# A change to a kernel

A Trainium2 kernel in Tile for eight cores. Each change is traced through the code before it is run; then its result is given, and at the end why.

## The inputs

From the reference program:

~~~python
kernel_name = 'mk_adj_preln_d2_adj_r2_f35004'
~~~

The reference program's inputs, by name, type and shape, before any split over the cores:

~~~text
x: bfloat16 [128, 64, 384]
adj: bfloat16 [128, 64, 64]
L0_gnn_Wl: bfloat16 [2, 384, 384]
L0_gnn_bl: bfloat16 [2, 384]
L0_gnn_Ws: bfloat16 [2, 384, 384]
L0_gnn_bs: bfloat16 [2, 384]
L0_gnn_Wr: bfloat16 [2, 384, 384]
L0_gnn_br: bfloat16 [2, 384]
L0_gnn_ln_w: bfloat16 [2, 384]
L0_gnn_ln_b: bfloat16 [2, 384]
L1_gnn_W_left: bfloat16 [384, 384]
L1_gnn_b_left: bfloat16 [384]
L1_gnn_W_self: bfloat16 [384, 384]
L1_gnn_b_self: bfloat16 [384]
L1_gnn_W_right: bfloat16 [384, 384]
L1_gnn_b_right: bfloat16 [384]
L1_gnn_gamma: bfloat16 [384]
L1_gnn_beta: bfloat16 [384]
~~~

## The kernel

This version passes the check below.

~~~python
import concourse.bass as bass
import concourse.tile as tile
from concourse import mybir
from concourse.kernels.custom_comms.operand import get_peer_info
from concourse.libnrt import PhysicalAddress
from concourse.replica_groups import logical_to_physical_core_id
F32 = mybir.dt.float32
BF16 = mybir.dt.bfloat16
ALU = mybir.AluOpType
ACTF = mybir.ActivationFunctionType
AX = mybir.AxisListType
ENG = mybir.EngineType
P = 128
D = 384
S = 64
NT = 8
GT = 2
NG = NT // GT
DE = D + 2
HW = 392
DS = D // 8
SCALE = float(1.0 / (384.0 ** 0.5))
EA, EB = 1.0073184967041016e-05, 1.6808509826660156e-05
def input_shard_spec():
    c = ("core_a", "core_b", "hbm")
    return {
        "x": (c, None, None),
        "adj": (c, None, None),
        "L1_gnn_W_left": (None, c),
        "L1_gnn_W_self": (None, c),
        "L1_gnn_W_right": (None, c),
    }
def bidx(l, k):
    return k * 2 + l if l < 2 else 6 + k
def kernel(tc, ins, outs):
    nc = tc.nc
    x, adj, out = ins["x"], ins["adj"], outs[0]
    w0src = [ins["L0_gnn_Wl"], ins["L0_gnn_Ws"], ins["L0_gnn_Wr"]]
    w2src = [ins["L1_gnn_W_left"], ins["L1_gnn_W_self"], ins["L1_gnn_W_right"]]
    pid = nc.sync.partition_id()
    with (
        tc.sbuf_pool(name="const", bufs=1) as cst,
        tc.sbuf_pool(name="work", bufs=2) as wk,
        tc.psum_pool(name="pproj", bufs=3) as pproj,
        tc.psum_pool(name="pctx", bufs=1) as pctx,
        tc.psum_pool(name="pu", bufs=1) as pu,
        tc.psum_pool(name="ptr", bufs=2) as ptr,
    ):
        xv = x[:].flatten_outer_dims().rearrange("(t p) d -> p t d", p=P)
        x0 = cst.tile([P, GT, D], BF16, name="x0")
        xr = cst.tile([P, NT - GT, D], BF16, name="xr")
        xt = [x0] + [xr[:, GT * (g - 1) : GT * g, :] for g in range(1, NG)]
        nc.sync.dma_start(out=x0[:], in_=xv[:, 0:GT, :])
        wn = {}
        def load_w(k):
            w_ = cst.tile([P, 3, D], BF16, name=f"wn{k}")
            nc.sync.dma_start(out=w_[:], in_=w0src[k][0].rearrange("(c p) d -> p c d", p=P))
            wn[k] = w_
        wsl = cst.tile([P, 2, 3, 3, DS], BF16, name="wsl")
        def load_rows(t_, r, src):
            nc.sync.dma_start(out=t_[r : r + src.shape[0], :], in_=src)
        adjn = cst.tile([S, 16, S], BF16, name="adjn")
        ident = cst.tile([P, P], BF16, name="ident")
        tri = cst.tile([P, 3, S], BF16, name="tri")
        bA = cst.tile([P, D], BF16, name="bA")
        bB = cst.tile([P, D], BF16, name="bB")
        nc.vector.memset(ident[:], 1.0)
        nc.vector.memset(tri[:], 1.0)
        nc.vector.memset(bA[:], 0.0)
        nc.vector.memset(bB[:], 0.0)
        load_w(1)
        load_w(0)
        for r, nm in ((0, "L0_gnn_bl"), (2, "L0_gnn_bs"), (4, "L0_gnn_br")):
            load_rows(bA, r, ins[nm][:, :])
        load_w(2)
        nc.sync.dma_start(out=adjn[:], in_=adj.rearrange("g i j -> i g j"))
        nc.sync.dma_start(out=xr[:], in_=xv[:, GT:NT, :])
        for k in (1, 0, 2):
            nc.sync.dma_start(
                out=wsl[:, 0, k], in_=w0src[k][1, :, bass.ds(pid * DS, DS)].rearrange("(c p) d -> p c d", p=P)
            )
        for k in (1, 0, 2):
            nc.sync.dma_start(out=wsl[:, 1, k], in_=w2src[k][:, :].rearrange("(c p) d -> p c d", p=P))
        for r, nm in ((3, "L0_gnn_ln_w"), (5, "L0_gnn_ln_b")):
            load_rows(bB, r, ins[nm][:, :])
        for r, nm in ((0, "L1_gnn_b_left"), (1, "L1_gnn_b_self"), (2, "L1_gnn_b_right")):
            load_rows(bB, r, ins[nm][:].unsqueeze(0))
        gbc = {}
        for nm, src in (
            ("g1", ins["L0_gnn_ln_w"][1]),
            ("b1", ins["L0_gnn_ln_b"][1]),
            ("g2", ins["L1_gnn_gamma"][:]),
            ("b2", ins["L1_gnn_beta"][:]),
        ):
            t_ = cst.tile([P, D], BF16, name=f"bc_{nm}")
            nc.sync.dma_start(out=t_[:], in_=src.partition_broadcast(P))
            gbc[nm] = t_
        every = [cst.tile([P, 8, GT * D], BF16, name=f"every{g}") for g in range(NG)]
        mine = [cst.tile([P, GT, D], BF16, name=f"mine{g}") for g in range(NG)]
        x2p = [cst.tile([P, GT, D], BF16, name=f"x2p{g}") for g in range(NG)]
        istk = cst.tile([P, S], BF16, name="istk")
        bdneg = cst.tile([P, P], BF16, name="bdneg")
        epsz = cst.tile([P, 2], BF16, name="epsz")
        mean1 = cst.tile([P, 1], BF16, name="mean1")
        nhalf = cst.tile([P, GT], F32, name="nhalf")
        H = [cst.tile([P, GT, 3, HW], BF16, name=f"H{i}") for i in range(2)]
        adjp = cst.tile([S, NG, 2, 2, S], BF16, name="adjp")
        wT = [cst.tile([P, 3, 3, D], BF16, name=f"wT{l}") for l in range(3)]
        wsh = [cst.tile([DS, 3, D], BF16, name=f"wsh{l}") for l in range(2)]
        bbc = {l: cst.tile([P, 3, D], BF16, name=f"bb{l}") for l in range(3)}
        bAc = cst.tile([P, D], BF16, name="bAc")
        bBc = cst.tile([P, D], BF16, name="bBc")
        gf = cst.tile([P, 3, 8], F32, name="gf")
        M3 = {a: [cst.tile([P, GT, 3, S], BF16, name=f"M3{a}{g}") for g in range(NG)] for a in "NP"}
        aT = {a: cst.tile([P, NT, S], BF16, name=f"aT{a}") for a in "NP"}
        def consts_first():
            nc.vector.memset(mean1[:], 1.0)
            nc.vector.memset(nhalf[:], -0.5)
            nc.gpsimd.affine_select(
                out=ident[:], in_=ident[:], pattern=[[-1, P]], compare_op=ALU.is_equal,
                fill=0.0, base=0, channel_multiplier=1,
            )
            for h in range(2):
                sl = slice(h * S, (h + 1) * S)
                nc.gpsimd.affine_select(
                    out=tri[sl, 0, :], in_=tri[sl, 0, :], pattern=[[-1, S]], compare_op=ALU.is_gt,
                    fill=0.0, base=0, channel_multiplier=1,
                )
                nc.gpsimd.affine_select(
                    out=tri[sl, 2, :], in_=tri[sl, 2, :], pattern=[[1, S]], compare_op=ALU.is_gt,
                    fill=0.0, base=0, channel_multiplier=-1,
                )
            nc.vector.memset(bdneg[:], 0.0)
            for h in range(2):
                sl = slice(h * S, (h + 1) * S)
                nc.vector.memset(bdneg[sl, sl], -1.0)
            nc.vector.memset(epsz[:, 0:1], 1e-10 * EA)
            nc.vector.memset(epsz[:, 1:2], 1e-10 * EB)
            for h_ in H:
                nc.vector.memset(h_[:, :, :, D : D + 1], EA)
                nc.vector.memset(h_[:, :, :, D + 1 : D + 2], EB)
            nc.vector.tensor_tensor(out=istk[:], in0=ident[:, 0:S], in1=ident[:, S:P], op=ALU.add)
            nc.vector.tensor_copy(tri[:, 1, :], istk[:])
        def rstd_of(v, n):
            r = wk.tile([P, n], F32, tag="rstd", bufs=4, name="rstd")
            nc.gpsimd.tensor_tensor(out=r[:], in0=v, in1=nhalf[:, 0:n], op=ALU.pow)
            return r
        nrm = {}
        done = set()
        def ln_chain(key, src, at=0, on_dve=False):
            d = {}
            def stats(t):
                if t == 0:
                    d["st"] = wk.tile([P, GT, 6], F32, tag="bnst", bufs=3, name="bnst")
                    d["mv"] = wk.tile([P, GT, 2], F32, tag="mv", bufs=4, name="mv")
                nc.vector.bn_stats(out=d["st"][:, t, :], in_=src[:, t, :])
            def finish():
                for t in range(GT):
                    nc.vector.bn_aggr(out=d["mv"][:, t, :], in_=d["st"][:, t, :])
                v = wk.tile([P, GT], F32, tag="v", bufs=3, name="v")
                nc.vector.tensor_scalar(out=v[:], in0=d["mv"][:, :, 1], scalar1=1e-5, scalar2=None, op0=ALU.add)
                d["r"] = rstd_of(v[:], GT)
                d["nm"] = wk.tile([P, GT], F32, tag="nm", bufs=3, name="nm")
                nrm[key] = wk.tile([P, GT, D], BF16, tag="nrm", bufs=6, name="nrm")
            def norm_dve():
                for t in range(GT):
                    nc.vector.tensor_scalar(
                        out=nrm[key][:, t, :], in0=src[:, t, :], scalar1=d["mv"][:, t, 0:1], scalar2=d["r"][:, t : t + 1],
                        op0=ALU.subtract, op1=ALU.mult,
                    )
                done.add(key)
            def shift():
                nc.vector.scalar_tensor_tensor(
                    out=d["nm"][:], in0=d["mv"][:, :, 0], scalar=-1.0, in1=d["r"][:], op0=ALU.mult, op1=ALU.mult
                )
            def norm_act():
                for t in range(GT):
                    nc.scalar.activation(
                        out=nrm[key][:, t, :], in_=src[:, t, :], func=ACTF.Identity,
                        scale=d["r"][:, t : t + 1], bias=d["nm"][:, t : t + 1],
                    )
                done.add(key)
            head = [("V", at, 0.47, lambda: stats(0)), ("V", at, 0.47, lambda: stats(1)), ("V", at, 0.25, finish)]
            if on_dve:
                return head + [("V", at, 0.6, norm_dve)]
            return head + [("V", at, 0.07, shift), ("A", at, 0.83, norm_act)]
        def transpose_relu(n_, affine):
            hT = wk.tile([P, GT, 3, P], BF16, tag="hT", bufs=3, name="hT")
            for t in range(GT):
                tp = ptr.tile([P, 3, P], BF16, tag="tr", name="tr")
                for c in range(3):
                    nc.tensor.transpose(tp[:, c, :], n_[:, t, c::3], ident[:])
                if affine:
                    for c in range(3):
                        nc.scalar.activation(
                            out=hT[:, t, c, :], in_=tp[:, c], func=ACTF.Relu, bias=gf[:, c, 5:6], scale=gf[:, c, 3:4],
                        )
                else:
                    nc.scalar.activation(out=hT[:, t], in_=tp[:], func=ACTF.Relu)
            return hT
        def prep_units(k, on_act):
            d = {}
            def mean():
                mps = ptr.tile([P, 3], F32, tag="tr", name="wmean")
                for c in range(3):
                    for e in range(3):
                        nc.tensor.matmul(
                            mps[:, c : c + 1], lhsT=wn[k][:, e, c::3], rhs=mean1[:],
                            start=(c == 0 and e == 0), stop=(e == 2), skip_group_check=True,
                        )
                d["m"] = wk.tile([P, 3], F32, tag="wms", bufs=3, name="wms")
                if on_act:
                    nc.scalar.mul(d["m"][:], mps[:], -1.0 / D)
                else:
                    nc.vector.tensor_scalar(out=d["m"][:], in0=mps[:], scalar1=-1.0 / D, scalar2=None, op0=ALU.mult)
            def unit(c):
                if c == 0:
                    mean()
                tp = ptr.tile([P, D], BF16, tag="tr", name="wtr")
                for e in range(3):
                    nc.tensor.transpose(tp[:, e * P : (e + 1) * P], wn[k][:, e, c::3], ident[:])
                m_ = d["m"][:, c : c + 1]
                if on_act:
                    nc.scalar.activation(out=wT[0][:, c, k, :], in_=tp[:], func=ACTF.Identity, bias=m_)
                else:
                    nc.vector.tensor_scalar(out=wT[0][:, c, k, :], in0=tp[:], scalar1=m_, scalar2=None, op0=ALU.add)
            return [lambda c=c: unit(c) for c in range(3)]
        def prep_share(l):
            mps = ptr.tile([DS, 3], F32, tag="tr", name="smean")
            for k in range(3):
                for e in range(3):
                    nc.tensor.matmul(
                        mps[:, k : k + 1], lhsT=wsl[:, l, k, e, :], rhs=mean1[:],
                        start=(k == 0 and e == 0), stop=(e == 2), skip_group_check=True,
                    )
            m_ = wk.tile([DS, 3], F32, tag="wms", bufs=3, name="sms")
            nc.vector.tensor_scalar(out=m_[:], in0=mps[:], scalar1=-1.0 / D, scalar2=None, op0=ALU.mult)
            for k in range(3):
                tp = ptr.tile([DS, D], BF16, tag="tr", name="str")
                for e in range(3):
                    nc.tensor.transpose(tp[:, e * P : (e + 1) * P], wsl[:, l, k, e, :], ident[:])
                nc.vector.tensor_scalar(out=wsh[l][:, k, :], in0=tp[:], scalar1=m_[:, k : k + 1], scalar2=None, op0=ALU.add)
        def share(l):
            inc = cc.remote_dma_broadcast_einops(
                wT[l + 1][:].rearrange("p c k e -> p c (k e)"), wsh[l][:].rearrange("p k e -> p (k e)"),
                remote_sem=cc.sems[NG + l], repeat="R (j c) f -> S (R j) c f", sizes={"c": 3},
            )
            cc.wait_inc(cc.sems[NG + l], inc, acquire=[wT[l + 1][:]])
        def centre_b(src, dst):
            st = wk.tile([P, 6], F32, tag="b9st", name="b9st")
            mv = wk.tile([P, 2], F32, tag="b9mv", name="b9mv")
            nc.vector.bn_stats(out=st[:], in_=src[:])
            nc.vector.bn_aggr(out=mv[:], in_=st[:])
            nc.vector.tensor_scalar(out=dst[:], in0=src[:], scalar1=mv[:, 0:1], scalar2=None, op0=ALU.subtract)
        def prep_gf():
            tp = ptr.tile([P, 3, 8], BF16, tag="tr", name="gtr")
            for c in range(3):
                nc.tensor.transpose(tp[:, c, 0:7], bB[0:7, c::3], ident[0:7, 0:7])
            nc.vector.tensor_copy(gf[:, :, 0:7], tp[:, :, 0:7])
        def prep_b(l, k):
            ps = pproj.tile([P, D], F32, tag="proj", name="bps")
            src, r = (bAc, k * 2 + l) if l < 2 else (bBc, k)
            nc.tensor.matmul(ps[:], lhsT=ident[:, r : r + 1].to_broadcast([P, P]), rhs=src[:], start=True, stop=True)
            nc.scalar.copy(out=bbc[l][:, k, :], in_=ps[:])
        def prep_adjT(arr):
            if arr == "P":
                av = adjn[:].rearrange("p (g h t) j -> p h g t j", h=2, t=2)
                for h in range(2):
                    nc.gpsimd.tensor_copy(adjp[:, :, :, h, :], av[:, h])
            tp = ptr.tile([P, NT, S], BF16, tag="tr", name="adjT")
            for g in range(NG):
                for t in range(GT):
                    b = 4 * g
                    if arr == "N":
                        src = adjn[:, b + 2 * t : b + 2 * t + 2, :].rearrange("p a j -> p (a j)")
                    else:
                        src = adjp[:, g, t].rearrange("p a j -> p (a j)")
                    nc.tensor.transpose(tp[:, g * GT + t, :], src, ident[0:S, 0:S])
            nc.scalar.copy(out=aT[arr][:], in_=tp[:])
        def mask_piece(arr, g):
            for t in range(GT):
                nc.vector.tensor_tensor(
                    out=M3[arr][g][:, t], in0=aT[arr][:, g * GT + t, :].unsqueeze(1).to_broadcast([P, 3, S]), in1=tri[:], op=ALU.mult
                )
        def scores(hT):
            u = pu.tile([P, GT, S], F32, tag="u", name="u")
            for t in range(GT):
                for c in range(3):
                    for h in range(2):
                        cols = hT[:, t, c, h * S : (h + 1) * S]
                        nc.tensor.matmul(
                            u[h * S : (h + 1) * S, t, :], lhsT=cols, rhs=cols,
                            start=(t == 0 and c == 0), stop=False, skip_group_check=True,
                        )
            m = wk.tile([P, GT], F32, tag="m", name="m")
            nc.vector.tensor_reduce(out=m[:], in_=u[:], axis=AX.X, op=ALU.max)
            dm = wk.tile([P, GT, S], BF16, tag="dm", name="dm")
            nc.vector.tensor_tensor(
                out=dm[:], in0=istk[:].unsqueeze(1).to_broadcast([P, GT, S]),
                in1=m[:].unsqueeze(2).to_broadcast([P, GT, S]), op=ALU.mult,
            )
            return u, dm
        def project(l, k, t, hT):
            ps = pproj.tile([P, D], F32, tag="proj", name="proj")
            for c in range(3):
                nc.tensor.matmul(
                    ps[:], lhsT=hT[:, t, c, :], rhs=wT[l][:, c, k, :],
                    start=(c == 0), stop=(c == 2),
                )
            return ps
        def evac(ps, l, k, t, Ht):
            nc.vector.tensor_tensor(out=Ht[:, t, k, 0:D], in0=ps[:], in1=bbc[l][:, k, :], op=ALU.add)
        def context(E, AM, Ht):
            cx = pctx.tile([P, GT, 512], F32, tag="cx", name="cx")
            for k in (0, 1, 2):
                for h in range(2):
                    for t in range(GT):
                        nc.tensor.matmul(
                            cx[t * S : (t + 1) * S, h, 0:DE],
                            lhsT=AM[h * S : (h + 1) * S, t, k, :], rhs=Ht[h * S : (h + 1) * S, t, k, 0:DE],
                            start=(k == 0), stop=(k == 2), skip_group_check=True,
                        )
                if k == 0:
                    for h in range(2):
                        for t in range(GT):
                            nc.tensor.matmul(
                                cx[t * S : (t + 1) * S, h, D:DE],
                                lhsT=E[h * S : (h + 1) * S, t, :], rhs=epsz[h * S : (h + 1) * S, :],
                                start=False, stop=False, skip_group_check=True,
                            )
            return cx
        def moments(cx):
            v = wk.tile([P, GT], F32, tag="ssq", name="ssq")
            for t in range(GT):
                junk = wk.tile([P, DE], BF16, tag="junk", name="junk")
                nc.scalar.activation(
                    out=junk[:], in_=cx[:, t, 0:DE], func=ACTF.Square, scale=SCALE, accum_out=v[:, t : t + 1]
                )
            return rstd_of(v[:], GT)
        def normalise(cx, r):
            n_ = wk.tile([P, GT, D], BF16, tag="nrm", bufs=6, name="nrm")
            for t in range(GT):
                nc.scalar.activation(out=n_[:, t, :], in_=cx[:, t, 0:D], func=ACTF.Copy, scale=r[:, t : t + 1])
            return n_
        def affine(n_, y2, gn, bn):
            y = wk.tile([P, GT, D], BF16, tag="y", bufs=3, name="y")
            nc.vector.tensor_tensor(out=y[:], in0=n_[:], in1=gbc[gn][:].unsqueeze(1).to_broadcast([P, GT, D]), op=ALU.mult)
            for t in range(GT):
                nc.gpsimd.tensor_tensor(out=y2[:, t, :], in0=y[:, t, :], in1=gbc[bn][:], op=ALU.add)
        def residual(y2, x2, pg):
            nc.vector.tensor_tensor(out=x2[:], in0=y2[:], in1=xt[pg][:], op=ALU.add)
            for t in range(GT):
                for h in range(2):
                    nc.sync.dma_start(out=x2p[pg][t * S : (t + 1) * S, h, :], in_=x2[h * S : (h + 1) * S, t, :])
        def relu_add(y2, res, out_t, t):
            nc.vector.scalar_tensor_tensor(
                out=out_t[:, t, :], in0=y2[:, t, :], scalar=0.0, in1=res[:, t, :], op0=ALU.max, op1=ALU.add
            )
        def phys(arm, logical):
            return PhysicalAddress.from_phys(logical_to_physical_core_id(logical, arm.node_id_4), node_id=arm.node_id_4)
        def route(arm, src, dst):
            return get_peer_info(phys(arm, src), phys(arm, dst))
        ov = out.rearrange("(r g h k) s d -> g h s r k d", r=8, g=NG, h=2, k=2)
        steps = [(0, 0), (0, 1), (0, 2), (1, 0), (0, 3), (1, 1), (1, 2), (1, 3), (2, 0), (2, 1), (2, 2), (2, 3)]
        ARR = ("N", "P", "N")
        with (
            tc.collective(
                replica_groups=[list(range(8))], shared_outs=[e[:] for e in every] + [wT[1][:], wT[2][:]], sems=NG + 2
            ) as cc,
            tc.manual_schedule(engines={ENG.PE, ENG.Activation, ENG.DVE, ENG.Pool}),
        ):
            def send(g):
                for arm in tc.SwitchCoreId([ENG.Pool], n=512):
                    rank = arm.logical % 8
                    root = arm.logical - rank
                    if rank == 0:
                        cc.wait_entry_barrier(synchronizes=[every[g][:]])
                        total = 0
                        for r in range(1, 8):
                            total += bin(route(arm, root + r, root).peer_dma_mask).count("1")
                        cc.wait_inc(cc.sems[g], total, acquire=[every[g][:]])
                    else:
                        to = route(arm, arm.logical, root)
                        cc.remote_dma(
                            every[g][:, rank, :], mine[g][:].rearrange("p t d -> p (t d)"), remote_sem=cc.sems[g],
                            pid=to.peer_pid, routing_id=to.peer_routing_id, dma_engine_mask=to.peer_dma_mask,
                        )
                with tc.If(pid == 0):
                    for h in range(2):
                        sl = slice(h * S, (h + 1) * S)
                        for k in range(2):
                            nc.sync.dma_start(out=ov[g, h, :, 0:1, k, :], in_=mine[g][sl, k, :].unsqueeze(1))
                            nc.sync.dma_start(
                                out=ov[g, h, :, 1:8, k, :],
                                in_=every[g][sl].rearrange("p r (k d) -> p r k d", k=2)[:, 1:8, k, :],
                            )
            chains = []
            def drain(eng, budget, now):
                for ch in chains:
                    while ch and ch[0][0] == eng and ch[0][1] <= now and ch[0][2] <= budget + 0.06:
                        budget -= ch[0][2]
                        ch.pop(0)[3]()
                chains[:] = [ch for ch in chains if ch]
                return budget
            def finish_chain(key):
                while key not in done:
                    for ch in chains:
                        if ch[-1][3] is keyed[key]:
                            ch.pop(0)[3]()
                            break
                    chains[:] = [ch for ch in chains if ch]
            keyed = {}
            def add_ln(key, src, pre=(), at=0, on_dve=False):
                ch = list(pre) + ln_chain(key, src, at, on_dve)
                keyed[key] = ch[-1][3]
                chains.append(ch)
            consts_first()
            for p_ in ln_chain((0, 0), x0, 0, True):
                p_[3]()
            for f in prep_units(1, True):
                f()
            hT = transpose_relu(nrm[0, 0], False)
            for f in prep_units(0, False):
                f()
            centre_b(bA, bAc)
            u, dm = scores(hT)
            for k in (1, 0, 2):
                prep_b(0, k)
            prep_adjT("N")
            mask_piece("N", 0)
            units = prep_units(2, True)
            for g in range(1, NG):
                add_ln((0, g), xt[g], on_dve=(g == 1))
            chains.append([("V", 0, 0.34, lambda g=g: mask_piece("N", g)) for g in (1, 2, 3)])
            late = {
                0: [lambda: prep_share(0), lambda: share(0), lambda: prep_adjT("P")],
                1: [lambda: prep_share(1), lambda: share(1), prep_gf],
                2: [lambda: centre_b(bB, bBc)] + [lambda k=k: prep_b(1, k) for k in range(3)],
                4: [lambda k=k: prep_b(2, k) for k in range(3)],
            }
            post = None
            def one_unit():
                if units:
                    units.pop(0)()
            for s, (l, g) in enumerate(steps):
                Ht = H[s % 2]
                last = s + 1 == len(steps)
                if s == 1:
                    chains.append([("V", 0, 0.34, lambda g=g: mask_piece("P", g)) for g in range(NG)])
                ps10 = project(l, 1, 0, hT)
                ps11 = project(l, 1, 1, hT)
                if post:
                    pl, pg, pcx = post
                    r = moments(pcx)
                drain("V", 1.5, s)
                nc.scalar.copy(out=Ht[:, 0, 1, 0:D], in_=ps10[:])
                nc.tensor.matmul(
                    u[:].rearrange("p t i -> p (t i)"), lhsT=bdneg[:], rhs=dm[:].rearrange("p t i -> p (t i)"),
                    start=False, stop=True, skip_group_check=True,
                )
                E = wk.tile([P, GT, S], BF16, tag="E", name="E")
                nc.scalar.activation(out=E[:], in_=u[:], func=ACTF.Exp, scale=SCALE)
                nc.scalar.copy(out=Ht[:, 1, 1, 0:D], in_=ps11[:])
                AM = wk.tile([P, GT, 3, S], BF16, tag="AM", name="AM")
                for t in range(GT):
                    nc.vector.tensor_tensor(
                        out=AM[:, t], in0=E[:, t, :].unsqueeze(1).to_broadcast([P, 3, S]), in1=M3[ARR[l]][g][:, t], op=ALU.mult
                    )
                for t in range(GT):
                    nc.gpsimd.tensor_tensor(out=Ht[:, t, 1, 0:D], in0=Ht[:, t, 1, 0:D], in1=bbc[l][:, 1, :], op=ALU.add)
                for t in range(GT):
                    ps = project(l, 0, t, hT)
                    evac(ps, l, 0, t, Ht)
                    one_unit()
                if post:
                    n_ = normalise(pcx, r)
                    if pl == 0:
                        nrm[1, pg] = n_
                        done.add((1, pg))
                    else:
                        y2 = wk.tile([P, GT, D], BF16, tag="y2", bufs=3, name="y2")
                        first = ("V", s, 0.47, lambda n_=n_, y2=y2, pl=pl: affine(n_, y2, "g%d" % pl, "b%d" % pl))
                        if pl == 1:
                            x2 = wk.tile([P, GT, D], BF16, tag="x2", bufs=3, name="x2")
                            add_ln(
                                (2, pg), x2,
                                [
                                    first,
                                    ("A", s + 1, 0.73, lambda y2=y2: nc.scalar.activation(out=y2[:], in_=y2[:], func=ACTF.Relu)),
                                    ("V", s + 1, 0.47, lambda y2=y2, x2=x2, pg=pg: residual(y2, x2, pg)),
                                ],
                                s + 1,
                            )
                        else:
                            chains.insert(0, [
                                first,
                                ("V", s + 1, 0.47, lambda y2=y2, pg=pg: relu_add(y2, x2p[pg], mine[pg], 0)),
                                ("V", s + 1, 0.47, lambda y2=y2, pg=pg: (relu_add(y2, x2p[pg], mine[pg], 1), send(pg))),
                            ])
                if s == 0:
                    one_unit()
                drain("V", 0.7, s)
                drain("A", 1.6, s)
                for t in range(GT):
                    ps = project(l, 2, t, hT)
                    evac(ps, l, 2, t, Ht)
                if not last:
                    key = steps[s + 1]
                    finish_chain(key)
                    hTn = transpose_relu(nrm[key], key[0] == 1)
                drain("V", 0.5, s)
                for f in late.get(s, []):
                    f()
                cx = context(E, AM, Ht)
                if not last:
                    u, dm = scores(hTn)
                    hT = hTn
                post = (l, g, cx)
            for ch in chains:
                for p_ in ch:
                    p_[3]()
            pl, pg, pcx = post
            r = moments(pcx)
            n_ = normalise(pcx, r)
            y2 = wk.tile([P, GT, D], BF16, tag="y2", bufs=3, name="y2")
            affine(n_, y2, "g2", "b2")
            for t in range(GT):
                relu_add(y2, x2p[pg], mine[pg], t)
            send(pg)
~~~

## The check

Each version is built for the chip and then run in the instruction-level simulator with its race detector on. The run must end, and the outputs must be finite and agree with the reference within bounds. A version can fail by a data race, a semaphore race, a deadlock, NaN or inf, wrong values, a read of memory that it has not written, or a refusal by the build. The simulator fills memory that was never written with NaN and refuses most reads of bytes that still belong to an earlier tile. Tile gives a tile its slot at its first write; tiles of one tag take their slots in the order in which the code first writes them, while other ready work may be reordered; a deadlock over slots is found when the kernel is built. The race detector takes semaphore waits and drains, with what follows from them, as order. Queue order serves between TensorE's matmuls and transposes, except in the row-tile case below; on another engine it does not order a compute instruction's write after an earlier compute instruction's read, whatever the distance. It also counts as data races, when nothing orders them, two engines on one PSUM bank and 32-partition quadrant, reads included; two matmuls from different row tiles of one tiling mode into one bank and quadrant; and two Pool instructions in which different Q7 cores both read or both write the same 16 partitions, the cores being counted from each operand's start partition. A wait on an engine's compute instruction covers its earlier compute instructions. Most reads of SBUF or PSUM bytes last written under another tensor's name are refused, padding included.

## Change 1, to the kernel above

~~~diff
--- before.py
+++ after.py
@@ -19,6 +19,7 @@
 DE = D + 2
 HW = 392
 DS = D // 8
+WARM = 7
 SCALE = float(1.0 / (384.0 ** 0.5))
 EA, EB = 1.0073184967041016e-05, 1.6808509826660156e-05
 def input_shard_spec():
@@ -64,6 +65,8 @@
         tri = cst.tile([P, 3, S], BF16, name="tri")
         bA = cst.tile([P, D], BF16, name="bA")
         bB = cst.tile([P, D], BF16, name="bB")
+        wz = cst.tile([P, 512], BF16, name="wz")
+        nc.vector.memset(wz[:], 0.0)
         nc.vector.memset(ident[:], 1.0)
         nc.vector.memset(tri[:], 1.0)
         nc.vector.memset(bA[:], 0.0)
@@ -159,8 +162,13 @@
                     nc.vector.bn_aggr(out=d["mv"][:, t, :], in_=d["st"][:, t, :])
                 v = wk.tile([P, GT], F32, tag="v", bufs=3, name="v")
                 nc.vector.tensor_scalar(out=v[:], in0=d["mv"][:, :, 1], scalar1=1e-5, scalar2=None, op0=ALU.add)
+                if not on_dve:
+                    d["neg"] = wk.tile([P, GT], F32, tag="neg", bufs=3, name="neg")
+                    nc.vector.tensor_scalar(out=d["neg"][:], in0=d["mv"][:, :, 0], scalar1=-1.0, scalar2=None, op0=ALU.mult)
                 d["r"] = rstd_of(v[:], GT)
-                d["nm"] = wk.tile([P, GT], F32, tag="nm", bufs=3, name="nm")
+                if not on_dve:
+                    d["nm"] = wk.tile([P, GT], F32, tag="nm", bufs=3, name="nm")
+                    nc.gpsimd.tensor_tensor(out=d["nm"][:], in0=d["neg"][:], in1=d["r"][:], op=ALU.mult)
                 nrm[key] = wk.tile([P, GT, D], BF16, tag="nrm", bufs=6, name="nrm")
             def norm_dve():
                 for t in range(GT):
@@ -169,10 +177,6 @@
                         op0=ALU.subtract, op1=ALU.mult,
                     )
                 done.add(key)
-            def shift():
-                nc.vector.scalar_tensor_tensor(
-                    out=d["nm"][:], in0=d["mv"][:, :, 0], scalar=-1.0, in1=d["r"][:], op0=ALU.mult, op1=ALU.mult
-                )
             def norm_act():
                 for t in range(GT):
                     nc.scalar.activation(
@@ -180,23 +184,27 @@
                         scale=d["r"][:, t : t + 1], bias=d["nm"][:, t : t + 1],
                     )
                 done.add(key)
-            head = [("V", at, 0.47, lambda: stats(0)), ("V", at, 0.47, lambda: stats(1)), ("V", at, 0.25, finish)]
+            head = [("V", at, 0.47, lambda: stats(0)), ("V", at, 0.47, lambda: stats(1)), ("V", at, 0.35, finish)]
             if on_dve:
                 return head + [("V", at, 0.6, norm_dve)]
-            return head + [("V", at, 0.07, shift), ("A", at, 0.83, norm_act)]
+            return head + [("A", at, 0.83, norm_act)]
         def transpose_relu(n_, affine):
             hT = wk.tile([P, GT, 3, P], BF16, tag="hT", bufs=3, name="hT")
+            if affine:
+                tp = ptr.tile([P, 3, GT, P], BF16, tag="tr", name="tr")
+                for c in range(3):
+                    for t in range(GT):
+                        nc.tensor.transpose(tp[:, c, t, :], n_[:, t, c::3], ident[:])
+                for c in range(3):
+                    nc.scalar.activation(
+                        out=hT[:, :, c, :], in_=tp[:, c], func=ACTF.Relu, bias=gf[:, c, 5:6], scale=gf[:, c, 3:4],
+                    )
+                return hT
             for t in range(GT):
                 tp = ptr.tile([P, 3, P], BF16, tag="tr", name="tr")
                 for c in range(3):
                     nc.tensor.transpose(tp[:, c, :], n_[:, t, c::3], ident[:])
-                if affine:
-                    for c in range(3):
-                        nc.scalar.activation(
-                            out=hT[:, t, c, :], in_=tp[:, c], func=ACTF.Relu, bias=gf[:, c, 5:6], scale=gf[:, c, 3:4],
-                        )
-                else:
-                    nc.scalar.activation(out=hT[:, t], in_=tp[:], func=ACTF.Relu)
+                nc.scalar.activation(out=hT[:, t], in_=tp[:], func=ACTF.Relu)
             return hT
         def prep_units(k, on_act):
             d = {}
@@ -263,10 +271,6 @@
             nc.tensor.matmul(ps[:], lhsT=ident[:, r : r + 1].to_broadcast([P, P]), rhs=src[:], start=True, stop=True)
             nc.scalar.copy(out=bbc[l][:, k, :], in_=ps[:])
         def prep_adjT(arr):
-            if arr == "P":
-                av = adjn[:].rearrange("p (g h t) j -> p h g t j", h=2, t=2)
-                for h in range(2):
-                    nc.gpsimd.tensor_copy(adjp[:, :, :, h, :], av[:, h])
             tp = ptr.tile([P, NT, S], BF16, tag="tr", name="adjT")
             for g in range(NG):
                 for t in range(GT):
@@ -282,10 +286,13 @@
                 nc.vector.tensor_tensor(
                     out=M3[arr][g][:, t], in0=aT[arr][:, g * GT + t, :].unsqueeze(1).to_broadcast([P, 3, S]), in1=tri[:], op=ALU.mult
                 )
-        def scores(hT):
+        def scores(hT, chunked):
             u = pu.tile([P, GT, S], F32, tag="u", name="u")
-            for t in range(GT):
-                for c in range(3):
+            order = [(t, c) for t in range(GT) for c in range(3)]
+            if chunked:
+                order.sort(key=lambda tc_: tc_[1])
+            for t, c in order:
+                if True:
                     for h in range(2):
                         cols = hT[:, t, c, h * S : (h + 1) * S]
                         nc.tensor.matmul(
@@ -347,8 +354,7 @@
             nc.vector.tensor_tensor(out=y[:], in0=n_[:], in1=gbc[gn][:].unsqueeze(1).to_broadcast([P, GT, D]), op=ALU.mult)
             for t in range(GT):
                 nc.gpsimd.tensor_tensor(out=y2[:, t, :], in0=y[:, t, :], in1=gbc[bn][:], op=ALU.add)
-        def residual(y2, x2, pg):
-            nc.vector.tensor_tensor(out=x2[:], in0=y2[:], in1=xt[pg][:], op=ALU.add)
+        def permute(x2, pg):
             for t in range(GT):
                 for h in range(2):
                     nc.sync.dma_start(out=x2p[pg][t * S : (t + 1) * S, h, :], in_=x2[h * S : (h + 1) * S, t, :])
@@ -365,11 +371,14 @@
         ARR = ("N", "P", "N")
         with (
             tc.collective(
-                replica_groups=[list(range(8))], shared_outs=[e[:] for e in every] + [wT[1][:], wT[2][:]], sems=NG + 2
+                replica_groups=[list(range(8))], shared_outs=[e[:] for e in every] + [wT[1][:], wT[2][:]], sems=NG + 3
             ) as cc,
             tc.manual_schedule(engines={ENG.PE, ENG.Activation, ENG.DVE, ENG.Pool}),
         ):
-            def send(g):
+            def send(g, only=None):
+                ks = range(2) if only is None else (only,)
+                sem = cc.sems[g if only is None or only == 0 else NG + 2]
+                dst = every[g][:].rearrange("p r (k d) -> p r k d", k=2)
                 for arm in tc.SwitchCoreId([ENG.Pool], n=512):
                     rank = arm.logical % 8
                     root = arm.logical - rank
@@ -378,22 +387,19 @@
                         total = 0
                         for r in range(1, 8):
                             total += bin(route(arm, root + r, root).peer_dma_mask).count("1")
-                        cc.wait_inc(cc.sems[g], total, acquire=[every[g][:]])
+                        cc.wait_inc(sem, total, acquire=[dst[:, :, ks[0] : ks[-1] + 1, :]])
                     else:
                         to = route(arm, arm.logical, root)
                         cc.remote_dma(
-                            every[g][:, rank, :], mine[g][:].rearrange("p t d -> p (t d)"), remote_sem=cc.sems[g],
+                            dst[:, rank, ks[0] : ks[-1] + 1, :], mine[g][:, ks[0] : ks[-1] + 1, :], remote_sem=sem,
                             pid=to.peer_pid, routing_id=to.peer_routing_id, dma_engine_mask=to.peer_dma_mask,
                         )
                 with tc.If(pid == 0):
                     for h in range(2):
                         sl = slice(h * S, (h + 1) * S)
-                        for k in range(2):
+                        for k in ks:
                             nc.sync.dma_start(out=ov[g, h, :, 0:1, k, :], in_=mine[g][sl, k, :].unsqueeze(1))
-                            nc.sync.dma_start(
-                                out=ov[g, h, :, 1:8, k, :],
-                                in_=every[g][sl].rearrange("p r (k d) -> p r k d", k=2)[:, 1:8, k, :],
-                            )
+                            nc.sync.dma_start(out=ov[g, h, :, 1:8, k, :], in_=dst[sl, 1:8, k, :])
             chains = []
             def drain(eng, budget, now):
                 for ch in chains:
@@ -415,15 +421,21 @@
                 keyed[key] = ch[-1][3]
                 chains.append(ch)
             consts_first()
+            warm = pctx.tile([P, GT, 512], F32, tag="cx", name="warm")
+            for i in range(WARM):
+                nc.tensor.matmul(warm[:, 0, :], lhsT=wz[:, 0:P], rhs=wz[:], start=True, stop=True)
             for p_ in ln_chain((0, 0), x0, 0, True):
                 p_[3]()
             for f in prep_units(1, True):
                 f()
             hT = transpose_relu(nrm[0, 0], False)
+            centre_b(bA, bAc)
             for f in prep_units(0, False):
                 f()
-            centre_b(bA, bAc)
-            u, dm = scores(hT)
+            av = adjn[:].rearrange("p (g h t) j -> p h g t j", h=2, t=2)
+            for h in range(2):
+                nc.gpsimd.tensor_copy(adjp[:, :, :, h, :], av[:, h])
+            u, dm = scores(hT, False)
             for k in (1, 0, 2):
                 prep_b(0, k)
             prep_adjT("N")
@@ -486,13 +498,13 @@
                                 (2, pg), x2,
                                 [
                                     first,
-                                    ("A", s + 1, 0.73, lambda y2=y2: nc.scalar.activation(out=y2[:], in_=y2[:], func=ACTF.Relu)),
-                                    ("V", s + 1, 0.47, lambda y2=y2, x2=x2, pg=pg: residual(y2, x2, pg)),
+                                    ("V", s + 1, 0.47, lambda y2=y2, pg=pg, x2=x2: relu_add(y2, xt[pg], x2, 0)),
+                                    ("V", s + 1, 0.47, lambda y2=y2, pg=pg, x2=x2: (relu_add(y2, xt[pg], x2, 1), permute(x2, pg))),
                                 ],
                                 s + 1,
                             )
                         else:
-                            chains.insert(0, [
+                            chains.append([
                                 first,
                                 ("V", s + 1, 0.47, lambda y2=y2, pg=pg: relu_add(y2, x2p[pg], mine[pg], 0)),
                                 ("V", s + 1, 0.47, lambda y2=y2, pg=pg: (relu_add(y2, x2p[pg], mine[pg], 1), send(pg))),
@@ -513,17 +525,29 @@
                     f()
                 cx = context(E, AM, Ht)
                 if not last:
-                    u, dm = scores(hTn)
+                    u, dm = scores(hTn, key[0] == 1)
                     hT = hTn
                 post = (l, g, cx)
             for ch in chains:
                 for p_ in ch:
                     p_[3]()
             pl, pg, pcx = post
-            r = moments(pcx)
-            n_ = normalise(pcx, r)
+            r = []
+            for t in range(GT):
+                v = wk.tile([P, 1], F32, tag="vl", bufs=2, name="vl")
+                junk = wk.tile([P, DE], BF16, tag="junk", name="junk")
+                nc.scalar.activation(out=junk[:], in_=pcx[:, t, 0:DE], func=ACTF.Square, scale=SCALE, accum_out=v[:])
+                r.append(rstd_of(v[:], 1))
             y2 = wk.tile([P, GT, D], BF16, tag="y2", bufs=3, name="y2")
-            affine(n_, y2, "g2", "b2")
-            for t in range(GT):
-                relu_add(y2, x2p[pg], mine[pg], t)
-            send(pg)
+            n_ = wk.tile([P, D], BF16, tag="nl", bufs=1, name="nl")
+            nc.scalar.activation(out=n_[:], in_=pcx[:, 1, 0:D], func=ACTF.Copy, scale=r[1][:])
+            nc.vector.scalar_tensor_tensor(
+                out=y2[:, 0, :], in0=pcx[:, 0, 0:D], scalar=r[0][:], in1=gbc["g2"][:], op0=ALU.mult, op1=ALU.mult
+            )
+            nc.vector.tensor_tensor(out=y2[:, 0, :], in0=y2[:, 0, :], in1=gbc["b2"][:], op=ALU.add)
+            relu_add(y2, x2p[pg], mine[pg], 0)
+            send(pg, 0)
+            nc.vector.tensor_tensor(out=y2[:, 1, :], in0=n_[:], in1=gbc["g2"][:], op=ALU.mult)
+            nc.vector.tensor_tensor(out=y2[:, 1, :], in0=y2[:, 1, :], in1=gbc["b2"][:], op=ALU.add)
+            relu_add(y2, x2p[pg], mine[pg], 1)
+            send(pg, 1)
~~~

### Trace

1. Hunks in order.
   - `WARM = 7`; new const tile `wz` [128,512] BF16, memset on VectorE.
   - `finish`: new `neg` (bufs=3, VectorE write), `nm` now made on Pool in `finish`; `shift` removed; the cost of `finish` goes from 0.25 to 0.35.
   - `transpose_relu`: the affine form uses one `tp` [P,3,GT,P] BF16 in tag `tr`.
   - `prep_adjT("P")`: the two copies into `adjp` move to the prologue.
   - `scores(hT, chunked)`: order by c.
   - `residual` becomes `permute`, with `relu_add` onto `xt`.
   - `sems=NG + 3`; `send(g, only)` by half.
   - `warm` in tag `cx`; `centre_b(bA, bAc)` earlier.
   - `chains.append` for layer 2 in place of `insert(0, ...)`.
   - Tail split by half: `vl`, `nl`, two sends.

2. Warm-up. `warm` is [128,2,512] F32, 4 KiB, two banks, the same shape as `cx`. Each of the seven matmuls writes 512 fp32 columns, exactly one bank, from `wz`, which `nc.vector.memset(wz[:], 0.0)` fills whole. Nothing reads `warm`. Step 0's `context` takes the slot next, and its `start=(k == 0)` clears each bank and quadrant it uses. Those matmuls need `AM`, whose chain passes through PE work later than the warm-up, so order exists. It closes.

3. Affine transposes. `tp` is 3·2·128·2 = 1536 bytes, within one 2 KiB bank. The innermost runs are 128 elements, even, so the pairwise 2-byte transpose writes land in place as the Trainium skill's PSUM page describes. `tp[:, c]` is [128,2,128] and `hT[:, :, c, :]` is [128,2,128]; bias and scale are [128,1]. It closes.

4. Chunked scores. The order is (0,0),(1,0),(0,1),(1,1),(0,2),(1,2). `start=(t == 0 and c == 0)` fires first for each h, on quadrants 0-1 and then 2-3. The (1,0) matmul then finds clear bits and overwrites; later ones add. By the PSUM page's accumulation rule the sums are unchanged.

5. `adjp`. It is written in the prologue from `adjn`, whose DMA is already issued; `prep_adjT("P")` reads it in `late[0]`. Both operands start at partition 0 and neither is in PSUM. It closes.

6. `neg` and `nm`. `neg` is written before `rstd_of`, and `nm` by Pool from two SBUF tiles before `norm_act`. With `on_dve` neither is made, and beside `src` `norm_dve` reads only `mv` and `r`. Contents are right: -mean·rstd.

7. Does the new cost 0.35 change which closures `drain` runs, and so which writes are emitted? Chains before the step loop, in order: C1 = (0,1) on VectorE: 0.47, 0.47, 0.35, 0.6. C2 = (0,2): 0.47, 0.47, 0.35, then A 0.83. C3 = (0,3): the same. Cm = three `mask_piece("N", g)` at 0.34, for g = 1, 2, 3. The test is `ch[0][2] <= budget + 0.06`.
   - s=0, `drain("V", 1.5, s)`: C1 takes 0.47, 0.47, 0.35, leaving 0.21. The limit is 0.27: 0.6 fails, C2's and C3's 0.47 fail, Cm's 0.34 fails.
   - s=0, `drain("V", 0.7, s)`: C1 takes 0.6, leaving 0.10. Limit 0.16: nothing else.
   - s=0, `drain("A", 1.6, s)`: C2 and C3 have a V head. Nothing.
   - `finish_chain((0, 1))` finds the key in `done`.
   - s=0, `drain("V", 0.5, s)`: C2 takes 0.47, leaving 0.03. Limit 0.09: nothing else.

8. Step s=1 is (l,g) = (0,1). The chain of P masks is appended behind Cm. `drain("V", 1.5, s)`: C2 takes 0.47 (1.03 left) and 0.35 (0.68 left), then its head is A. C3 takes 0.47, leaving 0.21. Limit 0.27: C3's next 0.47 fails, Cm's 0.34 fails. No N mask has run apart from g=0.

9. The next VectorE code in that step is `in1=M3[ARR[l]][g][:, t]` with `ARR[0]` = "N" and g=1, thus tile `M3N1`. Who else could have written it? The only direct call is `mask_piece("N", 0)`; `one_unit` pops `prep_units(2, True)`; `late[0]` holds `prep_share(0)`, `share(0)` and `prep_adjT("P")`. None writes `M3N1`. Later in s=1, the 0.7 drain gives C3 0.47 (limit then 0.29) and the 0.5 drain gives C3 0.35 (limit 0.21), so Cm first runs at s=2, after the read in program order.

10. Resolving this against the passing code: with `finish` at 0.25, s=0's first drain leaves 0.31 with limit 0.37. C1's 0.6 and the 0.47s fail, but 0.34 fits, so `mask_piece("N", 1)` ran at s=0. At s=2 the drain of 1.5 reached the g=2 and g=3 masks in time. The old code therefore just fitted, and the extra 0.10 removes the write.

11. Can dependency tracking repair it? The read precedes the only write in code order, so the later write is ordered after the read, not before it. Manual scheduling on DVE keeps that order as well. The `M3N1` bytes hold nothing when `AM` reads them.

12. Remaining places, briefly.
   - `send(3, 0)` uses semaphore 3 and `send(3, 1)` semaphore 6, the last of the seven allocated; each has one wait with the same mask total. The halves of `dst` and `mine` match in shape.
   - In the tail, VectorE's `scalar_tensor_tensor` has one PSUM input, in bank 0, while ScalarE's Copy reads bank 1. ScalarE's earlier read of bank 0 precedes `r[0]`, which VectorE needs.
   - `relu_add(y2, xt[pg], x2, t)` equals the former ReLU plus add.
   - The second entry-barrier wait on `every[3]` rests on unseen code and stays undecided.

13. Ranking: the read of `M3N1` in step 1 is certain on every schedule, since the Python budget decides which instructions exist before it. It comes long before the sends. The forecast is a failure by a read of a tile that has never been written, reported at the `AM` multiply for g=1; any NaN downstream would be a consequence of it.

Verdict before the run: it reads memory that it has not written, or goes out of bounds (chance of passing: 3 in 100).

### Result

The version read memory that it had not written, or went out of bounds.

~~~text
concourse.bass_interp.WorkerFailure: Worker process crashed during simulation: 1 (exit code 1), 2 (exit code 1), 3 (exit code 1), 4 (exit code 1), 5 (exit code 1), 6 (exit code 1), 7 (exit code 1), 8 (exit code 1)
Worker 1 raised RuntimeError: Attempt to read data for sbuf tensor M3N1_191 (id: 54) accessed memory that's uninitialized
(The other workers' errors are in this exception's `raised`, and on stderr.)
~~~

## Trying a fix

Steps 7 to 10 found it: `M3N1` in the message is the tile that `AM` reads at s=1, and the 0.35 of `finish` leaves `mask_piece("N", 1)` unissued. Emission must not rest on the budget; the reader can request its mask, for N and P alike.

~~~diff
--- before.py
+++ after.py
@@ -283,4 +283,7 @@
             nc.scalar.copy(out=aT[arr][:], in_=tp[:])
         def mask_piece(arr, g):
+            if (arr, g) in done:
+                return
+            done.add((arr, g))
             for t in range(GT):
                 nc.vector.tensor_tensor(
@@ -474,4 +477,5 @@
                 nc.scalar.activation(out=E[:], in_=u[:], func=ACTF.Exp, scale=SCALE)
                 nc.scalar.copy(out=Ht[:, 1, 1, 0:D], in_=ps11[:])
+                mask_piece(ARR[l], g)
                 AM = wk.tile([P, GT, 3, S], BF16, tag="AM", name="AM")
                 for t in range(GT):
~~~

Each mask is now written once and before its first `AM` multiply. N1 is issued directly at s=1; the drains of s=2 issue N2, N3 and all four P masks, before s=3 needs P0. No tile or slot is added, and keys such as ("N", 1) cannot equal the numeric ones in `done`. What remains is a fault the crash hid, chiefly the split sends with their second entry-barrier wait on `every[3]`. Chance of passing: 82 in 100.

The patched version passed the check.

The pass confirms that the guarded call gives every mask a write before its read; it was not run on a chip. This cures the fault and keeps the whole change. N1 is now issued directly ahead of `AM`, so the filler slot chosen by `drain` is given up for it. Its queued entry, popped at s=2, still spends 0.34 of budget for no work. The second wait on `every[3]` raised no fault in this check.

## Why change 1 failed

The rule comes from the code and the message: a tile's first write must be issued before its read, and a later write cannot serve it. In the passing kernel only slack in the first drain of step 0 protected the read; no line asked for the mask. A chip would multiply by whatever bytes lay there, so group 1's context would be wrong; not run.

The trace in hindsight. Steps 7 to 9 decided it: the recounted budgets agree. Step 10 has one false clause: "At s=2 the drain of 1.5 reached the g=2 and g=3 masks in time". With 0.25, step 1's 0.7 drain also took the third chain's `finish`, so its 0.5 drain paid 0.07 for `shift` and then 0.34 for group 2; only group 3 was left to step 2. Step 12 left the second entry-barrier wait open as resting on unseen code; the patched version sends the same way and passed, which settles that doubt for the check only.

To carry over. When a change alters the costs, the items or their order in a budgeted queue, replay the queue by hand and confirm that each deferred write is still issued before the code that reads it, or let the reader request the write itself.
